# Second pass: when GpSimd stages the per-tile affine constants for the first normalisation, and what that staging waits for

A Trainium2 kernel in raw Bass, reviewed for correctness before it was run.

## The reference

~~~python
import numpy as np
import jax
import jax.numpy as jnp
def _softmax(x, axis=-1):
    return jax.nn.softmax(x, axis=axis)
def _gelu(x):
    return jax.nn.gelu(x, approximate=True)
def _silu(x):
    return jax.nn.silu(x)
def _sigmoid(x):
    return jax.nn.sigmoid(x)
def _layernorm(x, axis=-1, eps=1e-5):
    m = jnp.mean(x, axis=axis, keepdims=True)
    v = jnp.var(x, axis=axis, keepdims=True)
    return (x - m) / jnp.sqrt(v + eps)
def _scatter_add(tgt, idx, src, axis=0):
    return tgt.at[idx].add(src)
def _segment_sum(src, seg, n):
    return jax.ops.segment_sum(src, seg, n)
kernel_name = 'mk_conv_preact_d1_conv_nchw32_8ffce0'
def setup_inputs(seed: int = 0):
    np.random.seed(seed)
    _w = jnp.asarray
    def _rec_inputs():
        import jax
        import jax.numpy as jnp
        _gk = jax.random.key(seed)
        x = 7.572e-06 + 1 * jax.random.normal(jax.random.fold_in(_gk, 1), (4, 32, 384, 196), jnp.float32)
        return x
    x = _rec_inputs()
    def _L0_conv_setup():
        import jax, jax.numpy as jnp
        import numpy as np
        from jax import lax
        T, B, C, H, N = (4, 32, 384, 1536, 196)
        TAU = 1.5
        V_TH = 1.0
        EPS = 1e-05
        ALPHA = 2.0
        @jax.custom_vjp
        def spike_fn(v):
            return (v >= 0.0).astype(v.dtype)
        def _spike_fwd(v):
            return (spike_fn(v), v)
        def _spike_bwd(v, g):
            pi_half_alpha = np.pi / 2.0 * ALPHA
            grad = ALPHA / 2.0 / (1.0 + (pi_half_alpha * v) ** 2)
            return (g * grad,)
        spike_fn.defvjp(_spike_fwd, _spike_bwd)
        def lif(x_seq):
            def step(v, x):
                v = v + (x - v) / TAU
                s = spike_fn(v - V_TH)
                s_d = lax.stop_gradient(s)
                v = v * (1.0 - s_d)
                return (v, s)
            _, s_seq = lax.scan(step, jnp.zeros_like(x_seq[0]), x_seq)
            return s_seq
        def batchnorm(x, gamma, beta):
            mean = jnp.mean(x, axis=(0, 1, 3), keepdims=True)
            var = jnp.var(x, axis=(0, 1, 3), keepdims=True)
            g = gamma[None, None, :, None]
            b = beta[None, None, :, None]
            return g * (x - mean) * lax.rsqrt(var + EPS) + b
        key = jax.random.key(seed)
        ks = jax.random.split(key, 4)
        return {'x': jax.random.normal(ks[0], (T, B, C, N), jnp.float32), 'fc1_w': jax.random.normal(ks[1], (H, C), jnp.float32) / np.float32(np.sqrt(C)), 'fc1_b': jnp.zeros((H,), jnp.float32), 'fc1_gamma': jnp.ones((H,), jnp.float32), 'fc1_beta': jnp.zeros((H,), jnp.float32), 'fc2_w': jax.random.normal(ks[2], (C, H), jnp.float32) / np.float32(np.sqrt(H)), 'fc2_b': jnp.zeros((C,), jnp.float32), 'fc2_gamma': jnp.ones((C,), jnp.float32), 'fc2_beta': jnp.zeros((C,), jnp.float32)}
    _L0_conv_all = _L0_conv_setup()
    _L0_conv_in = {k: v for k, v in _L0_conv_all.items() if k in ('fc1_w', 'fc1_b', 'fc1_gamma', 'fc1_beta', 'fc2_w', 'fc2_b', 'fc2_gamma', 'fc2_beta', )}
    del _L0_conv_all
    return {
        "x": x,
        "L0_conv_fc1_w": _L0_conv_in["fc1_w"],
        "L0_conv_fc1_b": _L0_conv_in["fc1_b"],
        "L0_conv_fc1_gamma": _L0_conv_in["fc1_gamma"],
        "L0_conv_fc1_beta": _L0_conv_in["fc1_beta"],
        "L0_conv_fc2_w": _L0_conv_in["fc2_w"],
        "L0_conv_fc2_b": _L0_conv_in["fc2_b"],
        "L0_conv_fc2_gamma": _L0_conv_in["fc2_gamma"],
        "L0_conv_fc2_beta": _L0_conv_in["fc2_beta"],
    }
def reference(x, L0_conv_fc1_w, L0_conv_fc1_b, L0_conv_fc1_gamma, L0_conv_fc1_beta, L0_conv_fc2_w, L0_conv_fc2_b, L0_conv_fc2_gamma, L0_conv_fc2_beta):
    import jax
    import jax.numpy as jnp
    def _L0_conv_ref(x, fc1_w, fc1_b, fc1_gamma, fc1_beta, fc2_w, fc2_b, fc2_gamma, fc2_beta):
        import jax, jax.numpy as jnp
        import numpy as np
        from jax import lax
        T, B, C, H, N = (4, 32, 384, 1536, 196)
        TAU = 1.5
        V_TH = 1.0
        EPS = 1e-05
        ALPHA = 2.0
        @jax.custom_vjp
        def spike_fn(v):
            return (v >= 0.0).astype(v.dtype)
        def _spike_fwd(v):
            return (spike_fn(v), v)
        def _spike_bwd(v, g):
            pi_half_alpha = np.pi / 2.0 * ALPHA
            grad = ALPHA / 2.0 / (1.0 + (pi_half_alpha * v) ** 2)
            return (g * grad,)
        spike_fn.defvjp(_spike_fwd, _spike_bwd)
        def lif(x_seq):
            def step(v, x):
                v = v + (x - v) / TAU
                s = spike_fn(v - V_TH)
                s_d = lax.stop_gradient(s)
                v = v * (1.0 - s_d)
                return (v, s)
            _, s_seq = lax.scan(step, jnp.zeros_like(x_seq[0]), x_seq)
            return s_seq
        def batchnorm(x, gamma, beta):
            mean = jnp.mean(x, axis=(0, 1, 3), keepdims=True)
            var = jnp.var(x, axis=(0, 1, 3), keepdims=True)
            g = gamma[None, None, :, None]
            b = beta[None, None, :, None]
            return g * (x - mean) * lax.rsqrt(var + EPS) + b
        h = batchnorm(x, fc2_gamma, fc2_beta)
        h = lif(h)
        h = jnp.einsum('tbcn,hc->tbhn', h, fc1_w) + fc1_b[None, None, :, None]
        h = batchnorm(h, fc1_gamma, fc1_beta)
        h = lif(h)
        out = jnp.einsum('tbhn,ch->tbcn', h, fc2_w) + fc2_b[None, None, :, None]
        return out
    def _gn(v, G=16, eps=1e-5):
        B_, C_, H_, W_ = v.shape
        g = v.reshape(B_, G, C_ // G, H_, W_)
        m = jnp.mean(g, axis=(2, 3, 4), keepdims=True)
        s = jnp.var(g, axis=(2, 3, 4), keepdims=True)
        return ((g - m) / jnp.sqrt(s + eps)).reshape(v.shape)
    def _ln_c(v, eps=1e-6):
        m = jnp.mean(v, axis=1, keepdims=True)
        s = jnp.var(v, axis=1, keepdims=True)
        return (v - m) / jnp.sqrt(s + eps)
    def _ln_t(v, eps=1e-5):
        m = jnp.mean(v, axis=-1, keepdims=True)
        s = jnp.var(v, axis=-1, keepdims=True)
        return (v - m) / jnp.sqrt(s + eps)
    def _to_tokens(v):
        B_, C_, H_, W_ = v.shape
        return v.reshape(B_, C_, H_ * W_).transpose(0, 2, 1)
    def _from_tokens(t, like):
        B_, C_, H_, W_ = like.shape
        return t.transpose(0, 2, 1).reshape(B_, C_, H_, W_)
    x = x + _L0_conv_ref(_gn(x), L0_conv_fc1_w, L0_conv_fc1_b, L0_conv_fc1_gamma, L0_conv_fc1_beta, L0_conv_fc2_w, L0_conv_fc2_b, L0_conv_fc2_gamma, L0_conv_fc2_beta)
    return x
_drawn_inputs = setup_inputs
def setup_inputs(seed=0):
    import zlib
    import numpy as np
    out = dict(_drawn_inputs(seed))
    spreads = {'L0_conv_fc1_b': (0.0, 0.1),
     'L0_conv_fc1_gamma': (1.0, 0.2),
     'L0_conv_fc1_beta': (0.0, 0.1),
     'L0_conv_fc2_b': (0.0, 0.1),
     'L0_conv_fc2_gamma': (1.0, 0.2),
     'L0_conv_fc2_beta': (0.0, 0.1)}
    factors = {}
    for name, (base, spread) in spreads.items():
        noise = np.random.default_rng([zlib.crc32(name.encode()), seed]).standard_normal(out[name].shape)
        drawn = base * np.exp(spread * noise) if base else spread * noise
        out[name] = jnp.asarray(drawn.astype(out[name].dtype))
    for name, factor in factors.items():
        out[name] = (out[name] * factor).astype(out[name].dtype)
    return out
~~~

## The kernel before

This version passed the check below.

Parts that the change does not touch are left out, as marked.

~~~python
from contextlib import ExitStack
import concourse.bass as bass
from concourse import mybir
F32 = mybir.dt.float32
F16 = mybir.dt.float16
F8 = mybir.dt.float8e4
I32 = mybir.dt.int32
U32 = mybir.dt.uint32
ALU = mybir.AluOpType
ACT = mybir.ActivationFunctionType
AX = mybir.AxisListType
T, B, C, H, N = 4, 32, 384, 1536, 196
P = 128
PAIR = 2
G = B // PAIR
PN = PAIR * N
TN = T * PN
KC = C // P
HC = H // P
TOKENS = T * B * N
TAU = 1.5
EPS = 1e-5
XRING = 4
TOK = 112
NQ = TN // TOK // 2
KEPT_AFTER = (1, 3, 5, 6)
STRING = 4
SPIKE_WORDS = KC * TN // 4
AHEAD = 2
FIRST_KEPT = 2
HP = HC // 2
G1_JOBS = HC
G2_JOBS = KC
COVSCALE = 16384.0
def spiking_mlp(nc, x, fc1_w, fc1_b, fc1_gamma, fc1_beta, fc2_w, fc2_b, fc2_gamma, fc2_beta, out):
    with ExitStack() as ctx:
        def sb(name, shape, dt):
            return ctx.enter_context(nc.sbuf_tensor(name, shape, dt))
        def sem(name):
            return ctx.enter_context(nc.semaphore(name))
# ... lines 41 to 48 left out
        ones = sb("ones", [P, P], F32)
        affine1 = sb("affine1", [P, G, 2 * T * KC], F32)
        affine1_now = sb("affine1_now", [P, XRING, 2 * T * KC], F32)
        par1 = sb("par1", [P, 3, HC], F32)
        par2 = sb("par2", [P, 3, KC], F32)
# ... lines 54 to 66 left out
        NS = G * T * KC
# ... lines 68 to 74 left out
        h_kept = nc.dram_tensor("h_kept", (HC, P, TN), F32, kind="Internal").ap()
        XT = T * KC * PN
        QW = 2 * C
        ARENA = XRING * XT + KC * PN + STRING * QW // 2
# ... lines 79 to 84 left out
        CW = C + 1
# ... lines 86 to 107 left out
        psum = ctx.enter_context(nc.psum_tensor("psum", [P, 8, 512], F32))
        halves = psum[:, :, :].rearrange("p (f t) (b n) -> p f (t b) n", f=2, b=PAIR)[:, :, :, 0:N]
        gram = [psum[:, 0, 0:C], psum[:, 1, 0:C - P], psum[:, 2, 0:C - 2 * P]]
        GN_BANK, RATE_BANK, KEPT_BANK = 7, 3, 3
# ... lines 112 to 126 left out
        affine1_ready = sem("affine1_ready")
        affine1_copied = sem("affine1_copied")
        y_act = sem("y_act")
        y_pool = sem("y_pool")
        lif1_step = sem("lif1_step")
        spikes1_ready = sem("spikes1_ready")
# ... lines 133 to 157 left out
        stored = sem("stored")
        waited = {e: sem(f"waited_{e}") for e in ("sp", "act", "dve", "pool", "pe")}
        def wait_first(eng, name, semaphore, value):
            eng.wait_ge(semaphore, value)
            if not isinstance(value, int):
                eng.sem_inc(waited[name], 1)
        def dram(a, t, g):
            return a[t, bass.ds(g * PAIR, PAIR), :, :].rearrange("b (p k) n -> p b (k n)", k=KC)
        def second_pass(eng, tile):
            for r in range(XRING):
# ... lines 168 to 175 left out
        def _(sp):
# ... lines 177 to 187 left out
            def second_pass_moves(g, r, kept):
                if isinstance(g, int) and g == FIRST_KEPT + HC:
                    for n in range(2):
                        sp.wait_ge(kept_stored[n], 16 * 2 * HC)
                wait_first(sp, "sp", spikes1_ready, g + 1)
                sp.dma_start(spikes1_all[:, bass.ds(g * SPIKE_WORDS, SPIKE_WORDS)],
                             spikes1[:, r % 2, :, :].rearrange("p k n -> p (k n)").bitcast(U32)
                             ).then_inc(spikes1_kept[r % 2], 16)
                if not (isinstance(g, int) and g >= G - XRING):
                    load_tile(g + XRING, r)
                elif g == G - XRING:
                    sp.dma_start(w1_again, fc1_w.rearrange("(m p) c -> p m c", p=P)).then_inc(w_loaded[0], 16)
                if kept:
                    m = g - FIRST_KEPT
                    for t in range(T):
                        wait_first(sp, "sp", kept_read, m * T + (t + 1))
                        sp.dma_start(h_kept[bass.ds(m, 1), :, t * PN:(t + 1) * PN].rearrange("o p n -> (o p) n"),
                                     h_stage[:, t % 2, :]).then_inc(kept_stored[t % 2], 16)
            second_pass(sp, second_pass_moves)
# ... lines 207 to 231 left out
        def _(act):
# ... lines 233 to 256 left out
            for n in range(2):
                act.wait_ge(root_in, n + 1)
                src, dst = ((gn_var, gn_rstd), (tiny[:, 2, 0:KC], tiny[:, 3, 0:KC]))[n]
                act.activation(dst, src, ACT.Sqrt).then_inc(root_out, 1)
            act.sem_inc(y_act, XRING * T)
            act.sem_inc(turned_ready, 2)
            def normalise(g, r, rounds, t):
                if t == 0:
                    act.wait_ge(affine1_copied, g + 1)
                    act.wait_ge(x_loaded[r], rounds)
                act.activation(x_ring[:, r, t, :, 0, :], x_ring[:, r, t, :, 0, :], ACT.Identity,
                               scale=affine1_now[:, r, t * KC:t * KC + 1],
                               bias=affine1_now[:, r, T * KC + t * KC:T * KC + t * KC + 1]).then_inc(y_act, 1)
            def turn_out(g, r, q):
                place = (r * NQ + q)
# ... lines 272 to 276 left out
            def keep_out(g, t):
                m = g - FIRST_KEPT
                act.wait_ge(kept_done, m * T + (t + 1))
                if not (isinstance(m, int) and m == 0 and t < 2):
                    act.wait_ge(kept_stored[t % 2], m * 32 + 16 * (t // 2))
                act.activation(h_stage[:, t % 2, :], psum[:, KEPT_BANK, 0:PN], ACT.Copy).then_inc(kept_read, 1)
            X_ROUND = 16 * T
            first = (G // XRING) * X_ROUND
            for g in range(AHEAD):
                for t in range(T):
                    normalise(g, g, first + X_ROUND, t)
            def second_pass_act(g, r, kept):
                more = not (isinstance(g, int) and g >= G - AHEAD)
                rounds = (g - r) * (X_ROUND // XRING) + (first + X_ROUND + (X_ROUND if r + AHEAD >= XRING else 0))
                for q in range(NQ):
                    turn_out(g, r, q)
                    if kept and q in KEPT_AFTER:
                        keep_out(g, KEPT_AFTER.index(q))
                    if more and q % 2 == 0:
                        normalise(g + AHEAD, (r + AHEAD) % XRING, rounds, q // 2)
            second_pass(act, second_pass_act)
            act.wait_ge(root_in, 3)
            act.activation(tiny[:, 3, :], tiny[:, 2, :], ACT.Sqrt).then_inc(root_out, 1)
            def hidden(s, m):
                wait_first(act, "act", g1_done, s * G1_JOBS + (m + 1))
                if isinstance(s, int) and s * HP + m // 2 < 2:
                    pass
                else:
# ... lines 305 to 308 left out
            def job_half(s, m):
                if isinstance(s, int) and s == 0:
                    return m % 2
                return (m + m // 4 + parity[0]) % 2
# ... lines 313 to 340 left out
        def _(dve):
# ... lines 342 to 360 left out
            with dve.Fori(0, G // XRING) as i:
                for r in range(XRING):
                    wait_first(dve, "dve", x_loaded[r], i * (16 * T) + 16 * T)
                    for e in range(T * KC):
                        ins = dve.bn_stats(stats[:, bass.ds((i * XRING + r) * (6 * T * KC) + 6 * e, 6)],
                                           x_ring[:, r, e // KC, :, e % KC, :])
                    ins.then_inc(x_free, 1)
# ... lines 368 to 382 left out
            def newton_rsqrt(dst, var, tmp, n):
                dve.sem_inc(root_in, 1)
                dve.wait_ge(root_out, n)
                link(dve.reciprocal(dst, dst))
                link(dve.tensor_tensor(tmp, dst, dst, ALU.mult))
                link(dve.tensor_tensor(tmp, tmp, var, ALU.mult))
                link(dve.tensor_scalar(tmp, tmp, -0.5, 1.5, ALU.mult, ALU.add))
                link(dve.tensor_tensor(dst, dst, tmp, ALU.mult))
            dve.sem_inc(gn_sums, 1)
            sums = psum[:, GN_BANK, 0:G * T]
            dve.wait_ge(gn_sums, 2)
            link(dve.tensor_scalar(gn_mean, sums, 1.0 / C, None, ALU.mult))
            link(dve.tensor_tensor(by_chunk(mu), by_chunk(mu), over_chunks(gn_mean), ALU.subtract))
            link(dve.tensor_tensor(tmp_a, mu, mu, ALU.mult))
            link(dve.tensor_tensor(tmp_a, tmp_a, m2, ALU.add))
            dve.sem_inc(gn_sums, 1)
            dve.wait_ge(gn_sums, 4)
            link(dve.tensor_scalar(gn_var, sums, 1.0 / C, EPS, ALU.mult, ALU.add))
            newton_rsqrt(gn_rstd, gn_var, gn_tmp, 1)
            link(dve.tensor_tensor(by_chunk(mu), by_chunk(mu), over_chunks(gn_rstd), ALU.mult))
            bn_mean, bn_var, bn_rstd, bn_tmp, bn_scale = (tiny[:, i, 0:KC] for i in (1, 2, 3, 4, 5))
            link(dve.tensor_reduce(bn_mean, mu.rearrange("p (s k) -> p k s", k=KC), AX.X, ALU.add))
            link(dve.tensor_scalar(bn_mean, bn_mean, 1.0 / (G * T), None, ALU.mult))
            dve.tensor_tensor(gn_tmp, gn_rstd, gn_rstd, ALU.mult).then_inc(gn_squared, 1)
            link(dve.tensor_tensor(by_chunk(tmp_a), by_chunk(mu), over_slots(bn_mean), ALU.subtract))
            dve.wait_ge(gn_squared, 1)
            link(dve.tensor_tensor(by_chunk(tmp_b), by_chunk(m2), over_chunks(gn_tmp), ALU.mult))
            link(dve.tensor_tensor(tmp_a, tmp_a, tmp_a, ALU.mult))
            link(dve.tensor_tensor(tmp_a, tmp_a, tmp_b, ALU.add))
            link(dve.tensor_reduce(bn_var, tmp_a.rearrange("p (s k) -> p k s", k=KC), AX.X, ALU.add))
            link(dve.tensor_scalar(bn_var, bn_var, 1.0 / (G * T), EPS, ALU.mult, ALU.add))
            newton_rsqrt(bn_rstd, bn_var, bn_tmp, 2)
            dve.wait_ge(par_loaded, 96)
            link(dve.tensor_tensor(bn_scale, par2[:, 1, :], bn_rstd, ALU.mult))
            link(dve.scalar_tensor_tensor(out=gn_shift, in0=gn_mean, scalar=-1.0, in1=gn_rstd,
                                          op0=ALU.mult, op1=ALU.mult))
            for k in range(KC):
                a = affine1[:, :, k:T * KC:KC]
                b = affine1[:, :, T * KC + k:2 * T * KC:KC]
                link(dve.tensor_scalar(a, gn_rstd.rearrange("p (g t) -> p g t", g=G), bn_scale[:, k:k + 1],
                                       1.0 / TAU, ALU.mult, ALU.mult))
                link(dve.tensor_scalar(b, gn_shift.rearrange("p (g t) -> p g t", g=G), bn_mean[:, k:k + 1],
                                       bn_scale[:, k:k + 1], ALU.subtract, ALU.mult))
                link(dve.tensor_scalar(b, b, par2[:, 2, k:k + 1], 1.0 / TAU, ALU.add, ALU.mult))
            dve.sem_inc(affine1_ready, 1)
            KEEP = 1.0 - 1.0 / TAU
            HALF = KC * N
            def lif1(g, r):
                flat = [[x_ring[:, r, t, b, :, :].rearrange("p k n -> p (k n)") for b in range(PAIR)] for t in range(T)]
                state = [lif1_state[:, b * HALF:(b + 1) * HALF] for b in range(PAIR)]
                per_tile = 2 * PAIR * (T - 1)
                n = 0
                for t in range(T - 1):
                    if t == 0:
                        dve.wait_ge(y_act, g * T + (1 + XRING * T))
                        dve.wait_ge(y_pool, g * T + 1)
                    for b in range(PAIR):
                        if t > 0:
                            dve.wait_ge(lif1_step, g * per_tile + (n - 1))
                        dve.scalar_tensor_tensor(out=state[b], in0=flat[t][b], scalar=1.0, in1=flat[t][b],
                                                 op0=ALU.is_lt, op1=ALU.mult).then_inc(lif1_step, 1)
                        n += 1
                    dve.wait_ge(y_act, g * T + (t + 2 + XRING * T))
                    dve.wait_ge(y_pool, g * T + (t + 2))
                    for b in range(PAIR):
                        dve.wait_ge(lif1_step, g * per_tile + (n - 1))
                        dve.scalar_tensor_tensor(out=flat[t + 1][b], in0=state[b], scalar=KEEP, in1=flat[t + 1][b],
                                                 op0=ALU.mult, op1=ALU.add).then_inc(lif1_step, 1)
                        n += 1
                dve.wait_ge(turned, (g + 1) * NQ)
                dve.wait_ge(spikes1_kept[r % 2], kept_round(g, r))
                wait_first(dve, "dve", lif1_step, g * per_tile + n)
                dve.tensor_scalar(spikes1[:, r % 2, :, :].rearrange("p k (u n) -> p u k n", n=N),
                                  x_ring[:, r, :, :, :, :].rearrange("p t b k n -> p (t b) k n"),
                                  1.0, None, ALU.is_ge, saturate=False).then_inc(spikes1_ready, 1)
            def kept_round(g, r):
                return g * 8 - 8 * (r % 2) + 16
            dve.sem_inc(g2_read, 1)
            dve.sem_inc(spikes1_kept[0], 16)
            dve.sem_inc(spikes1_kept[1], 16)
            with dve.Fori(0, G // XRING) as i:
                for r in range(XRING):
                    lif1(i * XRING + r, r)
            dve.wait_ge(gram_step, G * NQ + STRING)
            rate = tiny[:, 6, 0:KC]
            for k in range(KC):
                dve.tensor_tensor(diag[:, k, :], gram[k][:, 0:P], ident[:, :], ALU.mult).then_inc(diag_ready, 1)
            dve.wait_ge(diag_ready, KC)
            link(dve.tensor_reduce(rate, diag, AX.X, ALU.add))
            link(dve.tensor_scalar(rate, rate, 1.0 / TOKENS, None, ALU.mult))
            dve.wait_ge(rates_ready, 1)
            link(dve.tensor_scalar(rate_row, psum[:, RATE_BANK, 0:C], COVSCALE / TOKENS, None, ALU.mult))
            for k in range(KC):
                link(dve.tensor_scalar(outer[:, k * P:C], rate_row[:, k * P:C], rate[:, k:k + 1], None, ALU.mult))
                if k < KC - 1:
                    dve.tensor_scalar(cov[:, k, C:CW], rate[:, k:k + 1], COVSCALE, None, ALU.mult)
                    link(dve.scalar_tensor_tensor(out=cov[:, k, k * P:C], in0=gram[k], scalar=COVSCALE / TOKENS,
                                                  in1=outer[:, k * P:C], op0=ALU.mult, op1=ALU.subtract))
                    link(dve.tensor_scalar(cov[:, k, (k + 1) * P:C], cov[:, k, (k + 1) * P:C], 2.0, None, ALU.mult))
                else:
                    dve.tensor_scalar(cov[:, k, C:CW], rate[:, k:k + 1], COVSCALE, None, ALU.mult)
                    link(dve.scalar_tensor_tensor(out=cov[:, k, k * P:C], in0=gram[k], scalar=COVSCALE / TOKENS,
                                                  in1=outer[:, k * P:C], op0=ALU.mult, op1=ALU.subtract))
                link(dve.tensor_copy(cov_hi[:, k, k * P:CW], cov[:, k, k * P:CW]))
                dve.tensor_tensor(cov_lo[:, k, k * P:CW], cov[:, k, k * P:CW], cov_hi[:, k, k * P:CW], ALU.subtract
                                  ).then_inc(cov_ready, 1)
            h_var, h_mean = tiny[:, 7, :], tiny[:, 8, :]
            dve.wait_ge(w_loaded[0], 32)
            for m in range(HC):
                dve.wait_ge(wcov_ready, m + 1)
                bank = 4 + m % 4
                if m >= 2:
                    dve.wait_ge(wcov_read, 2 * m - 2)
                dve.tensor_copy(h_mean[:, m:m + 1], psum[:, bank, C:CW]).then_inc(wcov_read, 1)
                dve.tensor_tensor_reduce(prod[:, m % 2, :].rearrange("p (k c) -> p k c", k=KC),
                                         psum[:, bank, 0:C].rearrange("p (k c) -> p k c", k=KC),
                                         w1_again[:, m, :].rearrange("p (c k) -> p k c", k=KC), 1.0, 0.0,
                                         ALU.mult, ALU.add, h_var[:, m:m + 1]).then_inc(wcov_read, 1)
            dve.wait_ge(wcov_read, 2 * HC)
            bias, gamma, beta = par1[:, 0, :], par1[:, 1, :], par1[:, 2, :]
            inv = scale1[:, 1, :]
            t2, t3, t4 = tiny[:, 2, :], tiny[:, 3, :], tiny[:, 4, :]
            for v in (h_var, h_mean):
                link(dve.tensor_tensor(v, v, inv, ALU.mult))
                link(dve.tensor_scalar(v, v, 1.0 / COVSCALE, None, ALU.mult))
            link(dve.tensor_tensor(h_mean, h_mean, bias, ALU.add))
            link(dve.tensor_scalar(t2, h_var, EPS, None, ALU.add))
            newton_rsqrt(t3, t2, t4, 3)
            link(dve.tensor_tensor(t3, t3, gamma, ALU.mult))
            link(dve.scalar_tensor_tensor(out=affine2[:, 0, :], in0=inv, scalar=1.0 / TAU, in1=t3,
                                          op0=ALU.mult, op1=ALU.mult))
            link(dve.tensor_tensor(t4, bias, h_mean, ALU.subtract))
            link(dve.tensor_tensor(t4, t4, t3, ALU.mult))
            link(dve.tensor_tensor(t4, t4, beta, ALU.add))
            link(dve.tensor_scalar(affine2[:, 1, :], t4, 1.0 / TAU, None, ALU.mult))
            dve.sem_inc(affine2_ready, 1)
            def lif2(s, q, slot):
                base = s * HP + q
                v = [hid[:, q % 2, :, t * PN:(t + 1) * PN] for t in range(T)]
                dve.wait_ge(g1_read, s * G1_JOBS + 2 * (q + 1))
                n = 0
                for t in range(T - 1):
                    dve.scalar_tensor_tensor(out=lif2_state, in0=v[t], scalar=1.0, in1=v[t],
                                             op0=ALU.is_lt, op1=ALU.mult).then_inc(lif2_step, 1)
                    n += 1
                    dve.wait_ge(lif2_step, base * 6 + n)
                    dve.scalar_tensor_tensor(out=v[t + 1], in0=lif2_state, scalar=KEEP, in1=v[t + 1],
                                             op0=ALU.mult, op1=ALU.add).then_inc(lif2_step, 1)
                    n += 1
                    if t < T - 2:
                        dve.wait_ge(lif2_step, base * 6 + n)
                if q == 0 and not (isinstance(s, int) and s < 2):
                    dve.wait_ge(g2_done, (s - 1) * G2_JOBS + 1)
                wait_first(dve, "dve", lif2_step, base * 6 + n)
                dve.tensor_scalar(spikes2[:, slot, 2 * q:2 * q + 2, :], hid[:, q % 2, :, :], 1.0, None, ALU.is_ge,
                                  saturate=False).then_inc(spikes2_ready, 1)
            def result(n, k, half):
                dve.wait_ge(g2_done, n * G2_JOBS + (k + 2))
                dve.wait_ge(resid_biased, n * G2_JOBS + (k + 1))
                dve.scalar_tensor_tensor(out=resid[:, :, k, :], in0=halves[:, half, :, :], scalar=scale2[:, 1, k:k + 1],
                                         in1=resid[:, :, k, :], op0=ALU.mult, op1=ALU.add).then_inc(g2_read, 1)
            def step(s, slot, first_result):
                for k in range(KC):
                    lif2(s, 2 * k, slot)
                    lif2(s, 2 * k + 1, slot)
                    result(s - 1, k, (first_result + k) % 2)
            for q in range(HP):
                lif2(0, q, 0)
            with dve.Fori(0, (G - 2) // 2) as i:
                for u in range(2):
                    step(i * 2 + (u + 1), (u + 1) % 2, u)
            step(G - 1, (G - 1) % 2, 0)
            for k in range(KC):
                result(G - 1, k, (1 + k) % 2)
        @block.gpsimd
        def _(pool):
            pool.memset(ones[:, :], 1.0).then_inc(consts_set, 1)
            pool.memset(ident[:, :], 0.0).then_inc(consts_set, 1)
            pool.memset(spikes_turned[:, 0, :, :], 0.0).then_inc(zeros_set, 1)
            pool.wait_ge(consts_set, 2)
            pool.affine_select(out=ident[:, :], in_=ident[:, :], compare_op=ALU.not_equal, fill=1.0, base=0,
                               pattern=[[-1, P]], channel_multiplier=1).then_inc(consts_set, 1)
            pool.wait_ge(consts_set, 3)
            pool.tensor_copy(ident8[:, :], ident[:, :], saturate=False).then_inc(consts_set, 1)
            for q in range(9 + HC):
                pool.wait_ge(w_hi_set, 2 * (q + 1))
                if q < 9:
                    cols, at_w = 512, (slice(None), q // 3, slice((q % 3) * 512, (q % 3 + 1) * 512))
                    high, low = w1_hi[at_w], w1_lo[at_w]
                else:
                    cols, high, low = C, w2_hi[:, q - 9, :], w2_lo[:, q - 9, :]
                pool.tensor_tensor(low, w_turned[:, q % 4, 0:cols], high, ALU.subtract).then_inc(w_lo_set, 1)
            pool.wait_ge(affine1_ready, 1)
            X_ROUND = 16 * T
            first = (G // XRING) * X_ROUND
            def second_pass_pool(g, r, kept):
                wait_first(pool, "pool", y_act, (g + 1) * T)
                pool.tensor_copy(affine1_now[:, r:r + 1, :], affine1[:, bass.ds(g, 1), :]).then_inc(affine1_copied, 1)
                wait_first(pool, "pool", affine1_copied, g + 1)
                wait_first(pool, "pool", x_loaded[r], (g - r) * (X_ROUND // XRING) + (first + X_ROUND))
                for t in range(T):
                    for k in (1, 2):
                        e = t * KC + k
                        ins = pool.tensor_scalar(x_ring[:, r, t, :, k, :], x_ring[:, r, t, :, k, :],
                                                 affine1_now[:, r, e:e + 1],
                                                 affine1_now[:, r, T * KC + e:T * KC + e + 1], ALU.mult, ALU.add)
                    ins.then_inc(y_pool, 1)
                if kept:
                    m = g - FIRST_KEPT
                    if not (isinstance(m, int) and m < 2):
                        wait_first(pool, "pool", kept_done, (m - 1) * T)
                    for w, half in enumerate((w1_hi, w1_lo)):
                        pool.tensor_copy(w_stage[:, r % 2, w, :, :], half[:, :, bass.ds(m * P, P)]
                                         ).then_inc(kept_weights, 1)
            second_pass(pool, second_pass_pool)
            def bring_back(s, slot):
                pool.tensor_copy(spikes1[:, slot, :, :].rearrange("p k n -> p (k n)").bitcast(U32),
                                 spikes1_all[:, bass.ds((s + 1) * SPIKE_WORDS, SPIKE_WORDS)]
                                 ).then_inc(spikes1_back, 1)
            def add_bias(n, k):
                wait_first(pool, "pool", resid_loaded, n * (16 * T) + 16 * T)
                pool.tensor_scalar(resid[:, :, k, :], resid[:, :, k, :], 1.0, par2[:, 0, k:k + 1], ALU.mult, ALU.add
                                   ).then_inc(resid_biased, 1)
            for r in range(2):
                pool.wait_ge(spikes1_kept[r], 16 * (G // 2 + 1))
            pool.wait_ge(turned, (G + 2) * NQ)
            bring_back(0, 0)
            bring_back(1, 1)
            def step(s, slot, more):
                for k in range(KC):
                    add_bias(s - 1, k)
                if more:
                    wait_first(pool, "pool", g1_done, s * G1_JOBS)
                    bring_back(s + 1, slot)
            with pool.Fori(0, (G - 4) // 2) as i:
                for u in range(2):
                    step(i * 2 + (u + 1), u, True)
            step(G - 3, 0, True)
            for s in (G - 2, G - 1, G):
                step(s, 0, False)
        @block.tensor
        def _(pe):
            pe.wait_ge(consts_set, 4)
            for q in range(9 + HC):
                if q >= 4:
                    pe.wait_ge(w_hi_set, 2 * (q - 3))
                if q < 9:
                    pe.wait_ge(w_scaled, 4 * (q % 3 + 1))
                    for i in range(4):
                        ins = pe.transpose(psum[:, q % 4, i * P:(i + 1) * P],
                                           w1_nat[:, 4 * (q % 3) + i, q // 3:C:KC], ident[:, :])
                else:
                    pe.wait_ge(w_scaled, HC + KC)
                    m = q - 9
                    for k in range(KC):
                        ins = pe.transpose(psum[:, q % 4, k * P:(k + 1) * P], w2_nat[:, k, m * P:(m + 1) * P],
                                           ident[:, :])
                ins.then_inc(w_transposed, 1)
            for n, v in enumerate((mu, tmp_a)):
                pe.wait_ge(gn_sums, 2 * n + 1)
                for k in range(KC):
                    ins = pe.matmul(psum[:, GN_BANK, 0:G * T], ones[:, :], v.rearrange("p (s k) -> p k s", k=KC)[:, k, :],
                                    start=(k == 0), stop=(k == KC - 1))
                ins.then_inc(gn_sums, 1)
            pe.wait_ge(zeros_set, 1)
            pe.wait_ge(w_hi_set, 2 * (9 + HC))
            for k in range(KC):
                ins = pe.matmul(gram[k], spikes_turned[:, 0, 0, 0:P], spikes_turned[:, 0, 1, k * P:C], start=True, stop=True)
            ins.then_inc(gram_step, STRING)
            pe.sem_inc(turned, 2 * NQ)
            pe.sem_inc(g2_done, 1)
            def turn(g, r, q):
                place = r * NQ + q
                wait_first(pe, "pe", turned_ready, g * NQ + (q + 1))
                for i in range(2):
                    for k in range(KC):
                        o = (2 * q + i) * TOK
                        ins = pe.matmul(psum[0:TOK, 4 + 2 * (place % 2) + i, k * P:(k + 1) * P],
                                        spikes1[:, r % 2, k, o:o + TOK], ident8[:, :], start=True, stop=True)
                ins.then_inc(turned, 1)
            def add_gram(g, r, q):
                place = (r * NQ + q) % STRING
                wait_first(pe, "pe", turned_ready, g * NQ + (q + 3))
                for i in range(2):
                    for k in range(KC):
                        ins = pe.matmul(gram[k], spikes_turned[0:TOK, place, i, k * P:(k + 1) * P],
                                        spikes_turned[0:TOK, place, i, k * P:C], start=False, stop=True,
                                        skip_group_check=True)
                ins.then_inc(gram_step, 1)
            def keep_product(g, r, t):
                m = g - FIRST_KEPT
                if t == 0:
                    wait_first(pe, "pe", kept_weights, m * 2 + 2)
                if not (isinstance(m, int) and m == 0 and t == 0):
                    wait_first(pe, "pe", kept_read, m * T + t)
                n = 0
                for w in range(2):
                    for k in range(KC):
                        ins = pe.matmul(psum[:, KEPT_BANK, 0:PN], w_stage[:, r % 2, w, k, :],
                                        spikes_tile0[:, k, t * PN:(t + 1) * PN], start=(n == 0), stop=(n == 2 * KC - 1))
                        n += 1
                ins.then_inc(kept_done, 1)
            def second_pass_pe(g, r, kept):
                wait_first(pe, "pe", spikes1_ready, g + 1)
                if isinstance(g, int) and g == FIRST_KEPT:
                    pe.wait_ge(spikes1_kept[0], 32)
                for q in range(NQ):
                    turn(g, r, q)
                    if q >= 1:
                        add_gram(g, r, q - 1)
                    if kept and q in KEPT_AFTER[:-1]:
                        keep_product(g, r, KEPT_AFTER.index(q))
                add_gram(g, r, NQ - 1)
                if kept:
                    keep_product(g, r, T - 1)
            second_pass(pe, second_pass_pe)
            pe.wait_ge(diag_ready, KC)
            pe.wait_ge(kept_read, HC * T)
            pe.matmul(psum[:, RATE_BANK, 0:C], ones[:, :], diag.rearrange("p k c -> p (k c)"), start=True, stop=True
                      ).then_inc(rates_ready, 1)
            pe.wait_ge(w_lo_set, 9 + HC)
            pe.wait_ge(turned_ready, G * NQ + 2)
            for m in range(HC):
                if m >= 4:
                    pe.wait_ge(wcov_read, 2 * (m - 3))
                for k in range(KC):
                    if m == 0:
                        pe.wait_ge(cov_ready, k + 1)
                    for w in (w1_hi, w1_lo):
                        for cv in (cov_hi, cov_lo):
                            ins = pe.matmul(psum[:, 4 + m % 4, k * P:CW], w[:, k, m * P:(m + 1) * P], cv[:, k, k * P:CW],
                                            start=(k == 0 and w is w1_hi and cv is cov_hi), stop=(k == KC - 1),
                                            skip_group_check=True)
                ins.then_inc(wcov_ready, 1)
            def first_product(s, m, half, slot):
                n = 0
                for w in (w1_hi, w1_lo):
                    for k in range(KC):
                        for t in range(T):
                            ins = pe.matmul(halves[:, half, t * PAIR:(t + 1) * PAIR, :], w[:, k, m * P:(m + 1) * P],
                                            spikes1[:, slot, k, t * PN:(t + 1) * PN],
                                            start=(n == 0), stop=(n == 2 * KC - 1))
                        n += 1
                ins.then_inc(g1_done, 1)
            def second_product(k, half, slot):
                n = 0
                for w in (w2_hi, w2_lo):
                    for m in range(HC):
                        for t in range(T):
                            ins = pe.matmul(halves[:, half, t * PAIR:(t + 1) * PAIR, :], w[:, m, k * P:(k + 1) * P],
                                            spikes2[:, slot, m, t * PN:(t + 1) * PN],
                                            start=(n == 0), stop=(n == 2 * HC - 1))
                        n += 1
                ins.then_inc(g2_done, 1)
            pe.wait_ge(spikes1_back, 1)
            for m in range(HC):
                if m == 1:
                    pe.wait_ge(wcov_read, 2 * HC)
                if m >= 2:
                    pe.wait_ge(g1_read, m - 1)
                first_product(0, m, m % 2, 0)
            def step(s, slot, first_half):
                wait_first(pe, "pe", spikes1_back, s + 1)
                j = 0
                for k in range(KC):
                    for i in range(4):
                        m = 4 * k + i
                        if j == 0:
                            wait_first(pe, "pe", g1_read, s * G1_JOBS)
                        elif i == 1 and k > 0:
                            wait_first(pe, "pe", g2_read, (s - 1) * G2_JOBS + (k + 1))
                        elif i == 0:
                            wait_first(pe, "pe", g1_read, s * G1_JOBS + m)
                        elif j == 1:
                            wait_first(pe, "pe", g2_read, (s - 1) * G2_JOBS + 1)
                        else:
                            wait_first(pe, "pe", g1_read, s * G1_JOBS + (m - 1))
                        first_product(s, m, (first_half + j) % 2, slot)
                        j += 1
                    if k == 0:
                        wait_first(pe, "pe", spikes2_ready, s * HP)
                    wait_first(pe, "pe", g1_read, s * G1_JOBS + (4 * k + 3))
                    second_product(k, (first_half + j) % 2, 1 - slot)
                    j += 1
            with pe.Fori(0, (G - 2) // 2) as i:
                for u in range(2):
                    step(i * 2 + (u + 1), (u + 1) % 2, u)
            for s in (G - 1, G):
                for k in range(KC):
                    if k == 0:
                        pe.wait_ge(spikes2_ready, s * HP)
                        pe.wait_ge(g1_read, (G - 1) * G1_JOBS)
                    pe.wait_ge(g2_read, (s - 1) * G2_JOBS + k)
                    second_product(k, (s - (G - 1) + k) % 2, (s - 1) % 2)
_INS = ["x", "L0_conv_fc1_w", "L0_conv_fc1_b", "L0_conv_fc1_gamma", "L0_conv_fc1_beta",
        "L0_conv_fc2_w", "L0_conv_fc2_b", "L0_conv_fc2_gamma", "L0_conv_fc2_beta"]
def kernel(**inputs):
# ... lines 780 to 784 left out
    for name in _INS:
        a = np.ascontiguousarray(inputs[name])
        arrays[f"in_{name}"] = a
        args.append(nc.dram_tensor(f"in_{name}", a.shape, mybir.dt.from_np(a.dtype), kind="ExternalInput").ap())
    args.append(nc.dram_tensor("out_0", (T, B, C, N), F32, kind="ExternalOutput").ap())
# ... lines 790 to 793 left out
~~~

## The change

In the second pass ScalarE normalises tiles `AHEAD` (two) ahead of the tile in hand, yet GpSimd copied a tile's scale and bias into `affine1_now` only on reaching that tile, which held ScalarE back. The copy becomes a helper, `copy_affine`. GpSimd runs it for tiles 0 and 1 before the pass and for tile g + 2 at the start of tile g. The helper waits until both engines have finished with the ring slot's previous tile. The copied values and the arithmetic are unchanged.

~~~diff
--- before.py
+++ after.py
@@ -574,11 +574,18 @@
                 pool.tensor_tensor(low, w_turned[:, q % 4, 0:cols], high, ALU.subtract).then_inc(w_lo_set, 1)
             pool.wait_ge(affine1_ready, 1)
             X_ROUND = 16 * T
             first = (G // XRING) * X_ROUND
+            def copy_affine(g, r):
+                wait_first(pool, "pool", y_act, (g + 1) * T)
+                if not (isinstance(g, int) and g < XRING):
+                    wait_first(pool, "pool", y_pool, (g - (XRING - 1)) * T)
+                pool.tensor_copy(affine1_now[:, r:r + 1, :], affine1[:, bass.ds(g, 1), :]).then_inc(affine1_copied, 1)
+            for g in range(AHEAD):
+                copy_affine(g, g)
             def second_pass_pool(g, r, kept):
-                wait_first(pool, "pool", y_act, (g + 1) * T)
-                pool.tensor_copy(affine1_now[:, r:r + 1, :], affine1[:, bass.ds(g, 1), :]).then_inc(affine1_copied, 1)
+                if not (isinstance(g, int) and g >= G - AHEAD):
+                    copy_affine(g + AHEAD, (r + AHEAD) % XRING)
                 wait_first(pool, "pool", affine1_copied, g + 1)
                 wait_first(pool, "pool", x_loaded[r], (g - r) * (X_ROUND // XRING) + (first + X_ROUND))
                 for t in range(T):
                     for k in (1, 2):
~~~

## The check

The check is the build for the chip, then a run in the instruction-level simulator with its race detector on. The run must end, and the outputs must be finite and agree with the reference within bounds. The ways it can end:

A. it passes
B. a data race: two accesses to the same memory (SBUF, PSUM or DRAM) that nothing orders, a PSUM bank conflict among them
C. a semaphore race: a wait that different increments can meet, or an increment or clear that is not ordered with a wait and can change what the wait sees
D. deadlock or hang: instructions wait on each other for ever, whether the build finds the cycle, the simulator stops, or the run times out
E. NaN or inf turns up in an output or on the way
F. wrong values: finite, but they differ from the reference by more than the check allows
G. a read of memory that was never written or still holds another tile's data, or an access out of bounds
H. the build refuses the kernel: no space, an operand or instruction that the hardware rules do not allow, or a check of the builder such as low-precision accumulation
I. the chip stops the program with an error

## The review, before the run

Constants: G = 16, T = 4, XRING = 4, AHEAD = 2, NQ = 7. The integer tests elsewhere (`g >= G - XRING` on SP, `m < 2` on GpSimd) imply that tiles 0–3 and 12–15 have Python integers for g, and 4–11 come from the loop.

**Slot reuse in `affine1_now` (highest risk).** The copy for tile h overwrites slot h % 4, last used by tile h − 4.
- ScalarE as reader: `y_act` starts at `XRING * T` = 16 and gains 4 per tile. The wait `(g + 1) * T` inside the helper therefore means tiles 0..h−4 are normalised. For h = 4 it is 20, so tile 0 is done.
- GpSimd as reader: `y_pool` starts at 0; DVE waits on it with no offset. The new wait `(g - (XRING - 1)) * T` is 4 for h = 4 and 48 for h = 15, again tiles 0..h−4. The increment sits on the k = 2 instruction, and k = 1 precedes it on the same engine.
- For h < 4 the slot has no earlier reader, so skipping the `y_pool` wait is right. The helper receives g + AHEAD, so tiles 0 and 1 skip it and tile 2 (h = 4) does not.

**Copy before use.** ScalarE's `act.wait_ge(affine1_copied, g + 1)` and GpSimd's own `affine1_copied, g + 1` wait for the (g+1)-th increment. Only GpSimd increments this semaphore, in tile order, so that increment is copy g. Two later copies may already be issued, but they increment after it. DVE already relies on the same in-order counting for `y_pool`, waiting for each t while four increments are queued.

**Counts.** There are 2 copies before the pass and 14 inside it (g = 0..13, with the guard `g >= G - AHEAD` dropping 14 and 15). That makes 16, and the largest wait is 16. In the loop g ≤ 11, so `bass.ds(g, 1)` reaches at most 13 of 16. The slot `(r + AHEAD) % XRING` matches the one ScalarE uses for g + 2.

**Deadlock.**
- ScalarE's normalise of tiles 0 and 1 needs copies 0 and 1. These need only `affine1_ready` and the initial 16 on `y_act`, which ScalarE posts before its first normalise.
- ScalarE tile g needs copy g + 2, issued at the start of GpSimd tile g.
- That copy needs ScalarE's normalise of tile g − 2, done during ScalarE tile g − 4 (or its prologue), and GpSimd's own tile g − 2.
- ScalarE tile g − 4 also passes through `keep_out`. That needs PE's kept product and `kept_weights`, which GpSimd issued in its tile g − 4.
- GpSimd tile g − 1 waits on `kept_done` only up to tile g − 3.
- Every edge points to earlier work, so there is no cycle.

**Ordering lost by moving the copy.** ScalarE may now normalise g + 2 before GpSimd reaches that tile. Its in-place write on `x_ring` is still gated by `x_loaded[r]`. From tile 4 on, that load follows `spikes1_ready` for the slot's previous tile, which follows DVE's waits on both `y_act` and `y_pool`. ScalarE writes chunk 0 and GpSimd chunks 1 and 2, so they do not overlap. Tiles 14 and 15 no longer wait on `y_act`, but GpSimd's multiply there needs only `x_loaded` and `affine1_copied`, and both waits remain.

**Source.** `affine1` is complete before `affine1_ready`, and no visible code rewrites it afterwards.

**Build.** Loop-valued waits go through `wait_first`, as elsewhere in the GpSimd block. Expressions such as `g - 3` and `g + 2` have precedents in `(g - r)` and `(s + 1)`. Operand shapes are those of the old copy. A few more register-valued waits per trip is small beside what PE and DVE carry.

**Numerics and NaN.** The values and operations are the same, and each slot is written before any read.

**Kept weights.** The `w_stage` section and its `kept_done` wait are untouched.

Least trust: the `y_act` / `y_pool` pair in `copy_affine`. An offset wrong by one tile would let a copy overwrite constants still in use. The numbers above close it.

Chances: A 94%, B 2%, C 1%, D 1%, E 0.3%, F 0.7%, G 0.3%, H 0.5%, I 0.2%.

Forecast: A.

## The result

The version passed the check.

## An earlier try

An earlier version of this change failed with a data race:

~~~text
RaceCondition: Single-core race (core 0)
WRITE(affine1_now) without proper synchronization with prior op READ(affine1_now) which is Pool instruction #35, but this WRITE is only synchronized with Pool instructions through #33.
Prior Instruction I-3349 :  PL TensorScalarPtr wait:S[x_loaded0]>=320 out=[dt.float32@arena_set+196:[[21528, 128], [588, 2], [1, 196]]] in=[dt.float32@arena_set+196:[[21528, 128], [588, 2], [1, 196]], dt.float32@affine1_now_set+1:[[96, 128], [1, 1]], dt.float32@affine1_now_set+13:[[96, 128], [1, 1]]] op0=AluOpType.mult reverse0=False op1=AluOpType.add reverse1=False apply_transpose=False is_tensor_scalar_addr=False is_scalar_tensor_tensor=False is_tensor_tensor_scan=False negate_second_output=False 
Current Instruction I-3370 :  PL TensorCopy wait:S[y_act]>=20 out=[dt.float32@affine1_now_set:[[96, 128], [1, 24]]] in=[dt.float32@affine1_set+96:[[384, 128], [1, 24]]]  update:S[affine1_copied]++1
~~~

From that version to this one:

~~~diff
--- before.py
+++ after.py
@@ -571,18 +571,20 @@
                     high, low = w1_hi[at_w], w1_lo[at_w]
                 else:
                     cols, high, low = C, w2_hi[:, q - 9, :], w2_lo[:, q - 9, :]
                 pool.tensor_tensor(low, w_turned[:, q % 4, 0:cols], high, ALU.subtract).then_inc(w_lo_set, 1)
             pool.wait_ge(affine1_ready, 1)
             X_ROUND = 16 * T
             first = (G // XRING) * X_ROUND
             def copy_affine(g, r):
                 wait_first(pool, "pool", y_act, (g + 1) * T)
+                if not (isinstance(g, int) and g < XRING):
+                    wait_first(pool, "pool", y_pool, (g - (XRING - 1)) * T)
                 pool.tensor_copy(affine1_now[:, r:r + 1, :], affine1[:, bass.ds(g, 1), :]).then_inc(affine1_copied, 1)
             for g in range(AHEAD):
                 copy_affine(g, g)
             def second_pass_pool(g, r, kept):
                 if not (isinstance(g, int) and g >= G - AHEAD):
                     copy_affine(g + AHEAD, (r + AHEAD) % XRING)
                 wait_first(pool, "pool", affine1_copied, g + 1)
                 wait_first(pool, "pool", x_loaded[r], (g - r) * (X_ROUND // XRING) + (first + X_ROUND))
                 for t in range(T):
~~~

## Why

**What the change had to keep.** `affine1_now` has four slots (`XRING = 4`). The copy for tile h overwrites the constants of tile h − 4. Two engines read them: ScalarE in `normalise` (chunk 0) and GpSimd in its own `tensor_scalar` pair (chunks 1 and 2). The copy must come after both.

**ScalarE's reads.** `y_act` starts at `XRING * T` = 16 and rises by 4 per tile. `wait_first(pool, "pool", y_act, (g + 1) * T)` asks for 20 when the helper's g is 4, so tile 0 has been normalised. For tiles 0 to 3 it asks for at most 16, which ScalarE posts before its first `normalise`. A version without this wait was not run.

**GpSimd's own reads.** The earlier try decides this place. It had the helper without the `y_pool` wait, and the detector stopped it.
- The write reads `affine1_set+96`, which is 4 × 24, and waits for `S[y_act]>=20`. It is the copy for tile 4 into slot 0, issued at the start of GpSimd's tile 2.
- The read takes `affine1_now_set+1` and `+13` (slot 0, e = 1) and waits for `S[x_loaded0]>=320`, which is 256 + 64. It is tile 0, t = 0, k = 1.

The same engine issued both, in that order. The Trainium skill's GPSIMD Engine Reference says that an instruction's completion holds back what waits on its semaphore, not the next Pool instruction. The detector likewise asked for a wait.

**Why the old code had the order without naming it.** At tile g − 1 GpSimd waited for `affine1_copied` to reach g, that is, for copy g − 1. In the old code that copy was issued after tile g − 2's reads. Copy g was therefore ordered after tile g − 4's reads, with room to spare.

Moving the copy two tiles earlier kept the same wait but weakened what it proves. When copy 4 is issued at tile 2, the newest such wait is tile 1's, for two copies. Copy 1 now sits before the pass, ahead of every read of tile 0. The message fits: if #33 is copy 1, then #34 is copy 2 and #35 is tile 0's first multiply. The numbering from the start of the program was not counted out.

**What the added line does.** `wait_first(pool, "pool", y_pool, (g - (XRING - 1)) * T)` asks for 4 at h = 4 and 48 at h = 15. The increment is on the k = 2 instruction of each t, after k = 1, so the count covers every read of tile h − 4. With this line and its `if` guard added, and nothing else changed, the check passes.

**Room on both sides.** At the start of GpSimd's tile g, h is g + 2, and its issued instructions bring `y_pool` to 4g. The wait asks for 4(g − 1). One tile less would leave the reads of tile h − 4 unordered. One tile more would still be met. Two tiles more would make GpSimd wait for multiplies it has not yet issued, and it would hang. None of these was run.

**Counts and ends.** There are two copies before the pass and fourteen inside it (`g >= G - AHEAD` drops the last two). The total is 16, the largest value waited for. Tiles 2 and 3 skip the `y_pool` wait, which would otherwise ask for −4 and 0; tile 4 is the first to take it.

**Not settled.** The detector reported one pair, so the same fault at later tiles in the earlier try is inferred. No timing is shown, so whether ScalarE waits less is open.

## On a chip

Nothing shown ran on a chip. The GPSIMD Engine Reference warns of stale reads when a different Q7 core wrote the partitions in the preceding Pool instruction, whereas this copy and these multiplies touch the same partitions, so it does not settle whether the earlier try would have gone wrong on silicon. In the passing version the order rests on semaphore waits in the code.

## The review in hindsight

The forecast was right. The deciding step was to treat `affine1_now` as having two readers and to check each with its own semaphore: `y_act` with its offset of 16, and `y_pool`, which "starts at 0". It worked both out as tiles 0..h−4. It also named this pair as the place deserving least trust, and the earlier try failed at exactly that place.

One gap is real. The review never asked what had ordered the copy after GpSimd's own reads in the old version, which had no `y_pool` wait in that block. The line `wait_first(pool, "pool", affine1_copied, g + 1)` did so, because each copy then sat just before its own tile's multiplies. Under "Copy before use" the review saw that "Two later copies may already be issued", but judged this only for the values being read. The same fact means the self-wait no longer proves that recent multiplies are done. Following it would have shown why the new wait is needed, beyond its number being right.

The slip it feared was an offset wrong by one tile. The shown failure was the wait missing altogether.

## What to carry to other kernels

When an instruction is moved earlier in one engine's stream, list the waits that used to come before it and work out again what each proves. A wait on the engine's own semaphore can order a buffer's reuse without saying so, and moving the producer can change that. On GpSimd, do not take program order as completion: before a slot is written again, check that a wait covers the last read by each engine that reads it, GpSimd included. Where the engine alone raises the semaphore it waits on, check that the count asked for is no higher than what it has issued by then.
